# A change to a kernel

A Trainium2 kernel in raw Bass. Each change is traced through the code before it is run; then its result is given, and at the end why.

## The inputs

From the reference program:

~~~python
kernel_name = 'mk_metaformer_d1_conv_nchw1024_r4_504821'
~~~

The reference program's inputs, by name, type and shape:

~~~text
x: float32 [8, 256, 16, 16]
L0_conv_w1: float32 [8, 8]
L0_conv_b1: float32 [8]
L0_conv_gn_gamma: float32 [8]
L0_conv_gn_beta: float32 [8]
L0_conv_w_dw: float32 [8, 1, 3, 3]
L0_conv_b_dw: float32 [8]
L0_conv_w_pw: float32 [8, 8]
L0_conv_b_pw: float32 [8]
L0_conv_w_fp: float32 [8, 8]
L0_conv_b_fp: float32 [8]
L0_ffn_Wg: float32 [256, 8]
L0_ffn_W1: float32 [8, 256, 1024]
L0_ffn_b1: float32 [8, 1024]
L0_ffn_W2: float32 [8, 1024, 256]
L0_ffn_b2: float32 [8, 256]
~~~

## The kernel

This version passes the check below. Parts that the changes do not touch are left out, as marked.

~~~python
from contextlib import ExitStack
import numpy as np
import concourse.bass as bass
from concourse import mybir
ALU = mybir.AluOpType
ACT = mybir.ActivationFunctionType
AX_X = mybir.AxisListType.X
F32 = mybir.dt.float32
F16 = mybir.dt.float16
I32 = mybir.dt.int32
U32 = mybir.dt.uint32
P = 128
B, C, H, W = 8, 256, 16, 16
PX = H * W
NTOK = B * PX
NBLK = NTOK // P
CG = 8
HALVES = C // P
NT = B * HALVES
# ... lines 20 to 25 stand in the diff
TILES = SLOTS_MOST // P + E - 1
TCOL = TILES + 1
TROWS = NTOK + P
EPS_C, EPS_G = 1e-6, 1e-5
XS, WS, HS = 64.0, 256.0, 16.0
PIECE = DC * F
EXPERT = 4 * PIECE
EARLY = 4
NSTG = 2
# ... lines 35 to 39 left out
def _columns(widths):
    at, out = 0, {}
    for name, n in widths:
        out[name] = slice(at, at + n)
        at += n
# ... lines 45 to 51 stand in the diff
                      ("bpwrow", P), ("wg", HALVES * E), ("b1e", E * FC)])
def build(nc, x_tok, x_chan, const, const16, params, w1, w2, b2, out):
    with ExitStack() as ctx:
        def sb(name, shape, dt=F32):
            return ctx.enter_context(nc.sbuf_tensor(name, shape, dt))
# ... lines 57 to 64 stand in the diff
        xln_pad = late[:, o:o + NT * PAD * PAD].rearrange("p (t h w) -> p t h w", h=PAD, w=PAD)
# ... lines 66 to 74 stand in the diff
        o += NT * NF
# ... lines 76 to 82 stand in the diff
        par = sb("par", [P, NPAR])
        b2c = sb("b2c", [P, E * C], F16)
# ... lines 85 to 96 stand in the diff
        pay = view(3200, 2 * NBLK * 2 * TCOL).rearrange("p (a k v i) -> p a k v i", a=2, k=NBLK, v=2)
        hot = xt[:, :, :].rearrange("p k c -> p (k c)").rearrange("p (a k r) -> p a k r", a=2, r=P)
        xg = view(0, UNROLL * C, F16).rearrange("p (s n) -> p s n", s=UNROLL)
# ... lines 100 to 105 left out
        mv = sb("mv", [P, NBLK, 2])
        rstd = sb("rstd", [P, NBLK])
# ... lines 108 to 116 stand in the diff
        rc = sb("rc", [P, NT, H + W])
        gbn6 = sb("gbn6", [P, NT, 6])
# ... lines 119 to 126 stand in the diff
        s2s = sb("s2s", [NT, 2, 16])
        s2c = sb("s2c", [P, NT])
        coef = sb("coef", [P, NT])
        bterm = sb("bterm", [P, NT])
        bias = sb("bias", [P, NT])
        fm = sb("fm", [P, NT, H])
        tmv = sb("tmv", [P, NBLK, 2])
        trs = sb("trs", [P, NBLK])
# ... lines 135 to 148 left out
        texp = sb("texp", [P, TCOL], I32)
        idx = sb("idx", [P, TCOL], I32)
# ... lines 151 to 158 stand in the diff
        def y_ps(s):
            return ps[:, 5 + s, :]
# ... lines 161 to 173 stand in the diff
        eps_set = sem("eps_set")
        var_c = sem("var_c")
# ... lines 176 to 178 left out
        var_t = sem("var_t")
        dev_t = sem("dev_t")
        tr_done = sem("tr_done")
        tr_copied = sem("tr_copied")
        dft_done = sem("dft_done")
        sq_done = sem("sq_done")
        mag_done = sem("mag_done")
# ... lines 186 to 192 stand in the diff
        gated_done = sem("gated_done")
        small_ready = sem("small_ready")
        small_mm = sem("small_mm")
        exp_in = sem("exp_in")
# ... lines 197 to 202 stand in the diff
        zt_done = sem("zt_done")
        t_done = sem("t_done")
        xn_done = sem("xn_done")
        xhi_done = sem("xhi_done")
        xlo_done = sem("xlo_done")
        logit_mm = sem("logit_mm")
# ... lines 209 to 215 left out
        b2_done = sem("b2_done")
        b2_zero = sem("b2_zero")
# ... lines 218 to 231 left out
        def wpiece(n, part):
            at = (n // 2) * EXPERT
# ... lines 234 to 242 stand in the diff
        xn_dram = xn_rows[0:NTOK, :].rearrange("(k p) c -> p k c", p=P)
        x_dram = x_tok.rearrange("(k p) c -> p k c", p=P)
        col = lambda name, k=0: par[:, PAR[name].start + k:PAR[name].start + k + 1]
        cc = lambda name: cst[:, CONST[name]]
        inner = lambda t0, n: xln_pad[:, t0:t0 + n, 1:1 + H, 1:1 + W]
# ... lines 248 to 257 left out
        def _(sp):
            sp.dma_start(x_t := xt[:, 0:4, :], x_dram[:, 0:4, :]).then_inc(x_in[0], 16)
            sp.dma_start(par[:, :], params).then_inc(const_in, 16)
            sp.dma_start(cst[:, :], const).then_inc(const_in, 16)
# ... lines 262 to 316 stand in the diff
            for s in range(2):
                pool.wait_ge(xn_out[s], 16 * (B // 2))
# ... lines 319 to 330 left out
            def add(j, n):
# ... lines 332 to 339 left out
                nc.gpsimd.indirect_dma_start(
                    out=out, out_offset=bass.IndirectOffsetOnAxis(
                        ap=idxc[:, UNROLL + s:UNROLL + s + 1].bitcast(U32), axis=0),
                    in_=yb[:, s, :], in_offset=None, compute_op=ALU.add).then_inc(add_out, 16)
# ... lines 344 to 355 left out
        def _(act):
            pieces = [0]
# ... lines 358 to 368 stand in the diff
                nc.scalar.activation(dst, var, ACT.Sqrt, bias=eps[:, 0:1]).then_inc(done, 1)
            act.wait_ge(eps_set, 1)
# ... lines 371 to 377 stand in the diff
                    deviation(rstd[:, 2 * b + 4:2 * b + 6], mv[:, 2 * b + 4:2 * b + 6, 1], eps_c, dev_c)
                act.wait_ge(tr_done, b + 1)
                nc.scalar.activation(inner(2 * b, 2), ps[:, b % 2, :].rearrange("p (t h w) -> p t h w", t=2, w=W),
                                     ACT.Copy).then_inc(tr_copied, 1)
                for t in (2 * b, 2 * b + 1):
# ... lines 383 to 427 stand in the diff
                split_hi()
            act.wait_ge(table_done, 1)
            def step(j, n):
# ... lines 431 to 435 left out
                for f in range(FC):
                    a = nc.scalar.activation(hid[:, s, f * P:(f + 1) * P], h_ps(s)[:, f * P:(f + 1) * P],
                                             ACT.Gelu_apprx_tanh,
                                             bias=par[:, bass.ds(e * FC + (PAR["b1e"].start + f), 1)],
                                             scale=1.0 / (XS * WS))
# ... lines 441 to 443 left out
        def _(pe):
            ident = cc("ident")
            dft = cc("dft").rearrange("p (c n) -> p c n", c=DC)
# ... lines 447 to 452 left out
            for b in range(B):
                pe.wait_ge(ln_done, b + 1)
                if b >= 2:
                    pe.wait_ge(tr_copied, b - 1)
# ... lines 457 to 460 left out
                m.then_inc(tr_done, 1)
                for a in range(HALVES):
                    t = 2 * b + a
# ... lines 464 to 508 stand in the diff
                if b >= 2:
                    pe.wait_ge(t_done, b - 1)
                pe.wait_ge(z_done, 2 * b + 2)
# ... lines 512 to 521 left out
                if b == B - 1:
                    m.then_inc(logit_mm, 1)
# ... lines 524 to 548 left out
            m.then_inc(table_mm, 1)
# ... lines 550 to 556 stand in the diff
                pe.wait_ge(g_in[g], 16 * (j + n // UNROLL) + 16)
# ... lines 558 to 563 left out
            def step(j, n):
# ... lines 565 to 574 left out
                for f in range(FC):
                    for c in range(DC if one else 0):
                        dst = h_ps(s)[:, f * P:(f + 1) * P]
# ... lines 578 to 597 left out
                    pe.matmul(y_ps(s)[:, 0:C], c16[:, C16["bias"]], b2c[:, bass.ds(e2 * C, C)],
                              start=False, stop=True).then_inc(l2_mm, 1)
# ... lines 600 to 605 left out
        def _(dve):
            v = nc.vector
            steps = [0]
            def link(ins):
# ... lines 610 to 622 stand in the diff
                                       in1=row.unsqueeze(1).broadcast_to([P, P // CG, CG]), op=ALU.mult)
            dve.wait_ge(const_in, 48)
            v.memset(eps_c, EPS_C)
            v.memset(eps_g, EPS_G).then_inc(eps_set, 1)
            v.memset(ones_row[:, :], 1.0)
            v.memset(w1d[:, :], 1.0 / C).then_inc(small_ready, 1)
            s1row, e1, m1 = prow[:, 0:CG], prow[:, 2 * CG:3 * CG], pcol[:, 0:1]
            link(v.tensor_reduce(out=m1, in_=par[:, PAR["betarow"]], axis=AX_X, op=ALU.max))
            v.tensor_scalar(prow[:, CG:2 * CG], par[:, PAR["betarow"]], m1, None, ALU.subtract).then_inc(exp_in, 1)
            def stats_c(b):
                if b % 2 == 0:
                    dve.wait_ge(x_in[b // 2], 16)
                for k in (2 * b, 2 * b + 1):
                    ins = v.bn_stats(bn6[:, k, :], xt[:, k, :])
                link(ins)
                for k in (2 * b, 2 * b + 1):
                    ins = v.bn_aggr(mv[:, k, :], bn6[:, k, :])
                ins.then_inc(var_c, 1)
            def norm_c(b):
                dve.wait_ge(dev_c, b + 1)
                link(v.reciprocal(rstd[:, 2 * b:2 * b + 2], rstd[:, 2 * b:2 * b + 2]))
                for k in (2 * b, 2 * b + 1):
# ... lines 645 to 655 stand in the diff
                    dve.wait_ge(spare_set, 32)
                v.scalar_tensor_tensor(out=mag[:, t, :], in0=sq[:, t % 2, 0:NF], scalar=TINY, in1=sq[:, t % 2, NF:2 * NF],
                                       op0=ALU.max, op1=ALU.add).then_inc(mag_done, 1)
            for b in range(3):
# ... lines 660 to 672 stand in the diff
            link(v.tensor_scalar(s1row, e1, pcol[:, 2:3], None, ALU.mult))
            v.tensor_tensor(out=prow[:, 3 * CG:4 * CG], in0=s1row, in1=par[:, PAR["wpw"]], op=ALU.mult)
            link(v.tensor_tensor(out=prow[:, 4 * CG:5 * CG], in0=s1row, in1=cc("own"), op=ALU.mult))
            vcol, s1col = pcol[:, 3:4], pcol[:, 4:5]
            v.tensor_reduce(out=vcol, in_=prow[:, 3 * CG:4 * CG], axis=AX_X, op=ALU.add)
            link(v.tensor_reduce(out=s1col, in_=prow[:, 4 * CG:5 * CG], axis=AX_X, op=ALU.add))
            v.tensor_scalar(pcol[:, 5:14], par[:, PAR["wdw"]], vcol, None, ALU.mult)
# ... lines 680 to 687 stand in the diff
                v.tensor_tensor(out=wgc[:, a, :], in0=par[:, PAR["wg"].start + a * E:PAR["wg"].start + (a + 1) * E],
                                in1=ps[:, 5, 0:E], op=ALU.subtract)
            diag(w1d[:, :], par[:, PAR["w1"]]).then_inc(small_ready, 1)
            diag(wpwd[:, :], par[:, PAR["wpw"]])
            link(v.tensor_reduce(out=prow[:, 5 * CG:6 * CG], in_=par[:, PAR["wfp"]].rearrange("p (o c) -> p o c", c=CG),
                                 axis=AX_X, op=ALU.add))
            diag(wfpd[:, :], prow[:, 5 * CG:6 * CG])
            for b in range(2, B):
# ... lines 696 to 709 stand in the diff
            v.tensor_tensor(out=r3[:, :, 2:3], in0=tot[:, :].unsqueeze(2), in1=rc[:, :, 0:1], op=ALU.subtract)
            for n, c in ((0, W - 1), (1, 0)):
                v.tensor_copy(q3[:, :, 1, n:n + 1], rc[:, :, H + c:H + c + 1])
                for d, r in ((0, H - 1), (2, 0)):
                    ins = v.tensor_tensor(out=q3[:, :, d, n:n + 1], in0=rc[:, :, H + c:H + c + 1],
# ... lines 715 to 723 left out
            v.tensor_scalar(dwm[:, :], dwm[:, :], 1.0 / PX, col("bdw"), ALU.mult, ALU.add).then_inc(small_ready, 1)
# ... lines 725 to 730 left out
            logits = ps[0:NT, 5, 128:256].rearrange("p (g c) -> p g c", c=CG)
            row = lambda n: s2r[:, n, :].rearrange("p (g c) -> p g c", c=CG)
# ... lines 733 to 740 stand in the diff
            for t in range(NT):
# ... lines 742 to 746 left out
            link(v.bn_stats(gbn6[:, NT - 1, :], gated[:, NT - 1, :]))
# ... lines 748 to 755 stand in the diff
            link(v.reciprocal(s2s[:, 0, :], s2s[:, 1, :]))
            v.tensor_tensor(out=row(2), in0=row(1), in1=wide(0), op=ALU.mult).then_inc(small_ready, 1)
# ... lines 758 to 761 left out
            link(v.tensor_tensor(out=coef[:, :], in0=s2c[:, :], in1=grs[:, :], op=ALU.mult))
            link(v.tensor_tensor(out=bterm[:, :], in0=coef[:, :], in1=gmv[:, :, 0], op=ALU.mult))
# ... lines 764 to 775 stand in the diff
                                in1=sig[:, t % 2, :].rearrange("p (h w) -> p h w", w=W), op=ALU.mult).then_inc(z_done, 1)
            def add_x(b):
                dve.wait_ge(zt_done, b + 1)
                v.tensor_tensor(out=xt[:, 2 * b:2 * b + 2, :], in0=ps[:, 2 + b % 2, :].rearrange("p (k c) -> p k c", c=C),
                                in1=xt[:, 2 * b:2 * b + 2, :], op=ALU.add).then_inc(t_done, 1)
            def stats_t(b):
                dve.wait_ge(t_done, b + 1)
                for k in (2 * b, 2 * b + 1):
                    ins = v.bn_stats(bn6[:, k, :], xt[:, k, :])
                link(ins)
                for k in (2 * b, 2 * b + 1):
                    ins = v.bn_aggr(tmv[:, k, :], bn6[:, k, :])
                ins.then_inc(var_t, 1)
            def norm_t(b):
                dve.wait_ge(dev_t, b + 1)
                link(v.reciprocal(trs[:, 2 * b:2 * b + 2], trs[:, 2 * b:2 * b + 2]))
                link(v.tensor_scalar(trs64[:, 2 * b:2 * b + 2], trs[:, 2 * b:2 * b + 2], XS, None, ALU.mult))
                for k in (2 * b, 2 * b + 1):
                    if k >= 2:
                        dve.wait_ge(xlo_done, k - 1)
                        dve.wait_ge(xhi_done, k - 1)
                    v.tensor_scalar(xn[:, k % 2, :], xt[:, k, :], tmv[:, k, 0:1], trs64[:, k:k + 1],
                                    ALU.subtract, ALU.mult).then_inc(xn_done, 1)
                for k in (2 * b, 2 * b + 1):
# ... lines 800 to 816 stand in the diff
                                 in1=trs[:, :].unsqueeze(2).broadcast_to([P, NBLK, E]), op=ALU.mult))
            dve.wait_ge(dve_step, steps[0])
# ... lines 819 to 825 left out
            link(v.tensor_tensor(out=cmp_gt, in0=cmp_gt, in1=cmp_eq, op=ALU.add))
            link(v.tensor_reduce(out=rank[:, :, :], in_=cmp_gt, axis=AX_X, op=ALU.add))
# ... lines 828 to 833 stand in the diff
            link(v.tensor_tensor(out=over, in0=cnt[:, :].unsqueeze(2).broadcast_to([P, E, NBLK]),
                                 in1=cc("steps").unsqueeze(1).broadcast_to([P, E, NBLK]), op=ALU.is_gt))
            link(v.tensor_reduce(out=tcnt[:, 0, :], in_=over, axis=AX_X, op=ALU.add))
            low = view(2176 + E * NBLK, E * E).rearrange("p (e j) -> p e j", j=E)
            link(v.tensor_tensor(out=low, in0=cc("before").rearrange("p (e j) -> p e j", j=E),
                                 in1=tcnt[:, 0, :].unsqueeze(1).broadcast_to([P, E, E]), op=ALU.mult))
# ... lines 840 to 846 left out
            for a in range(TOP_K):
                v.tensor_tensor(out=picked[:, a, 0], in0=pick[:, a], in1=slot[:, :, :], op=ALU.mult)
                ins = v.tensor_tensor(out=picked[:, a, 1], in0=pick[:, a], in1=sgl[:, :, :], op=ALU.mult)
# ... lines 850 to 855 left out
            v.tensor_copy(slotf[:, 0], sloti[:, 1])
# ... lines 857 to 862 stand in the diff
                                in1=slotf[:, 1, a, :].unsqueeze(2).broadcast_to([P, NBLK, P]), op=ALU.is_equal)
                link(v.tensor_tensor(out=pay[:, a, :, 0, :], in0=cc("tiles").unsqueeze(1).broadcast_to([P, NBLK, TCOL]),
# ... lines 865 to 870 left out
            link(v.tensor_tensor(out=texpf[:, :, :], in0=cc("tiles").unsqueeze(2).broadcast_to([P, TCOL, E]),
# ... lines 872 to 879 stand in the diff
            def rows_T(j, n):
# ... lines 881 to 885 left out
            def halves(j, n):
# ... lines 887 to 892 left out
                v.scalar_tensor_tensor(out=hlo[:, s, :], in0=hid[:, s, :], scalar=HS, in1=hhi[:, s, :],
                                       op0=ALU.mult, op1=ALU.subtract).then_inc(h_done, 1)
            def scaled(j, n):
# ... lines 896 to 900 left out
                v.tensor_scalar(yb[:, s, :], y_ps(s)[:, C:2 * C], gate, None, ALU.mult).then_inc(ylo_done, 1)
                dve.wait_ge(ylo_done, i + 1)
                v.scalar_tensor_tensor(out=yb[:, s, :], in0=y_ps(s)[:, 0:C], scalar=gate, in1=yb[:, s, :],
                                       op0=ALU.mult, op1=ALU.add).then_inc(y_done, 1)
# ... lines 905 to 917 left out
def _constants():
# ... lines 919 to 930 left out
    c[:, CONST["tiles"]] = np.arange(TCOL)
    c[:, CONST["before"]] = (np.arange(E)[None, :] < np.arange(E)[:, None]).ravel()
# ... lines 933 to 938 stand in the diff
    quarter = np.round(turns * 4 * 4).astype(int) % 16
# ... lines 940 to 946 stand in the diff
    h[:, C16["ones"]] = 1
    h[:, C16["bias"]] = HS
    return c, h
def kernel(**inputs):
# ... lines 951 to 969 left out
    arrays = {
        "x_tok": np.ascontiguousarray(x.reshape(B, C, PX).transpose(0, 2, 1).reshape(NTOK, C)),
# ... lines 972 to 978 stand in the diff
    out = nc.dram_tensor("out", (TROWS, C), F32, kind="ExternalOutput").ap()
# ... lines 980 to 983 left out
~~~

## The check

Each version is built for the chip and then run in the instruction-level simulator with its race detector on. The run must end, and the outputs must be finite and agree with the reference within bounds. A version can fail by a data race, a semaphore race, a deadlock, NaN or inf, wrong values, a read of memory that it has not written, or a refusal by the build. The simulator fills memory that was never written with NaN and refuses most reads of bytes that still belong to an earlier tile. The race detector takes semaphore waits and drains, with what follows from them, as order. Queue order serves between TensorE's matmuls and transposes, except in the row-tile case below; on another engine it does not order a compute instruction's write after an earlier compute instruction's read, whatever the distance. It also counts as data races, when nothing orders them, two engines on one PSUM bank and 32-partition quadrant, reads included; two matmuls from different row tiles of one tiling mode into one bank and quadrant; and two Pool instructions in which different Q7 cores both read or both write the same 16 partitions, the cores being counted from each operand's start partition. A wait on an engine's compute instruction covers its earlier compute instructions. Most reads of SBUF or PSUM bytes last written under another tensor's name are refused, padding included.

## Change 1, to the kernel above

~~~diff
--- before.py
+++ after.py
@@ -20,6 +20,8 @@
 PAD = H + 2
 KW = W // 2 + 1
 NF = H * KW
+NMIX = 2 * NF + H + W
+TAPS = 3
 E, F, TOP_K = 8, 1024, 2
 DC, FC = C // P, F // P
 SLOTS_MOST = NTOK * TOP_K
@@ -45,7 +47,7 @@
     return out, at
 CONST, NCONST = _columns([("ident", P), ("blocks", P), ("resize", H), ("own", CG), ("iota", P),
                           ("tiles", TCOL), ("before", E * E), ("steps", NBLK), ("token", NBLK),
-                          ("spare", 1), ("dft", DC * 2 * NF)])
+                          ("spare", 1), ("spread", P), ("dft", DC * NMIX)])
 C16, NC16 = _columns([("ident", P), ("earlier", P), ("ones", P), ("bias", P)])
 PAR, NPAR = _columns([("w1", CG), ("wpw", CG), ("wdw", 9), ("b1", 1), ("gamma", 1), ("beta", 1),
                       ("bdw", 1), ("bpw", 1), ("bfp", 1), ("betarow", CG), ("wfp", CG * CG),
@@ -57,8 +59,9 @@
         def sem(name):
             return ctx.enter_context(nc.semaphore(name))
         xn_rows = nc.dram_tensor("xn_rows", [TROWS, 2 * C], F16, kind="Internal").ap()
-        wt = sb("wt", [P, E * EXPERT], F16)
+        wt = sb("wt", [P, E * EXPERT + NSTG * 2 * PIECE], F16)
         late = wt[:, EARLY * EXPERT:].bitcast(F32)
+        stg = late[:, 2 * (E - EARLY) * PIECE:].rearrange("p (s n) -> p s n", n=PIECE)
         xln_tok = late[:, 0:NBLK * C].rearrange("p (k c) -> p k c", c=C)
         x_cm = late[:, 0:NT * PX].rearrange("p (t n) -> p t n", n=PX)
         o = NBLK * C
@@ -66,9 +69,8 @@
         o += NT * PAD * PAD
         gated = late[:, o:o + NT * PX].rearrange("p (t n) -> p t n", n=PX)
         z = gated
-        b2f = late[0:2, o:o + E * C]
-        b2hi = late[0:2, o + E * C:o + E * C * 3 // 2].bitcast(F16)
-        b2lo = late[0:2, o + E * C * 3 // 2:o + 2 * E * C].bitcast(F16)
+        b2f = late[:, o:o + E * C]
+        b2hi = late[:, o + E * C:o + E * C * 3 // 2].bitcast(F16)
         o += NT * PX
         mag = late[:, o:o + NT * NF].rearrange("p (t n) -> p t n", n=NF)
         zrow = late[:, o:o + C].bitcast(F16)
@@ -76,7 +78,6 @@
         sg = late[:, o:o + NT * (H + W)].rearrange("p (t n) -> p t n", n=H + W)
         o += NT * (H + W)
         xt = sb("xt", [P, NBLK, C])
-        stg = sb("stg", [P, NSTG, PIECE])
         fb = sb("fb", [P, 6144])
         cst = sb("cst", [P, NCONST])
         c16 = sb("c16", [P, NC16], F16)
@@ -85,12 +86,13 @@
         def view(at, n, dt=F32):
             v = fb[:, at:at + n]
             return v if dt is F32 else v.bitcast(dt)
-        tapw = view(0, 9 * P).rearrange("p (k m) -> p k m", m=P)
-        coefw = view(1152, NT * P).rearrange("p (t m) -> p t m", m=P)
-        rf = view(3200, 2 * 512).rearrange("p (s n) -> p s n", s=2)
-        sq = view(4224, 2 * 2 * NF).rearrange("p (s n) -> p s n", s=2)
-        sig = view(4800, 2 * PX).rearrange("p (s n) -> p s n", s=2)
-        xn = view(5312, 2 * C).rearrange("p (s n) -> p s n", s=2)
+        tapw = view(1024, TAPS * 96).rearrange("p (k m) -> p k m", m=96)
+        coefw = view(1312, 4 * P).rearrange("p (t m) -> p t m", m=P)
+        shifted = view(1824, 2 * 512).rearrange("p (s n) -> p s n", s=2)
+        rf = view(2848, 2 * 512).rearrange("p (s n) -> p s n", s=2)
+        sq = view(3872, 2 * 2 * NF).rearrange("p (s n) -> p s n", s=2)
+        sig = view(4448, 2 * PX).rearrange("p (s n) -> p s n", s=2)
+        xn = view(4960, 2 * C).rearrange("p (s n) -> p s n", s=2)
         xrow = view(0, 1024, F16).rearrange("p (b k n) -> p b k n", b=2, k=2)
         cmp_gt = view(1152, NBLK * E * E).rearrange("p (k e j) -> p k e j", e=E, j=E)
         cmp_eq = view(2176, NBLK * E * E).rearrange("p (k e j) -> p k e j", e=E, j=E)
@@ -108,9 +110,9 @@
         eps = sb("eps", [P, 2])
         eps_c, eps_g = eps[:, 0:1], eps[:, 1:2]
         ones_row = sb("ones_row", [1, NT])
-        w1d = view(5824, P)
+        w1d = view(5472, P)
         wpwd = sb("wpwd", [P, P])
-        wfpd = view(5952, P)
+        wfpd = view(5600, P)
         prow = sb("prow", [P, 16 * CG])
         pcol = sb("pcol", [P, 32])
         wgc = sb("wgc", [P, HALVES, E])
@@ -119,8 +121,8 @@
         gmv = sb("gmv", [P, NT, 2])
         grs = sb("grs", [P, NT])
         tot = sb("tot", [P, NT])
-        r3 = sb("r3", [P, NT, 3])
-        q3 = sb("q3", [P, NT, 3, 2])
+        r3 = view(5728, NT * 3).rearrange("p (t a) -> p t a", a=3)
+        q3 = view(5776, NT * 6).rearrange("p (t a b) -> p t a b", a=3, b=2)
         s9 = late[:, o:o + NT * 9].rearrange("p (t a b) -> p t a b", a=3, b=3)
         dwm = sb("dwm", [P, NT])
         s2r = sb("s2r", [NT, 4, P])
@@ -151,8 +153,7 @@
         idxc = sb("idxc", [P, UNROLL + 2], I32)
         gates = sb("gates", [P, TCOL])
         ps = ctx.enter_context(nc.psum_tensor("ps", [P, 8, 512], F32))
-        WB = [6, 7, 0, 1]
-        GB = [4, 7]
+        QB, WB = [6, 7], [0, 1]
         xT_ps = ps[:, 0, 0:256].bitcast(F16)
         def h_ps(s):
             return ps[:, 1 + 2 * s:3 + 2 * s, :].rearrange("p b n -> p (b n)")
@@ -161,13 +162,17 @@
         const_in = sem("const_in")
         x_in = [sem(f"x_in{i}") for i in range(4)]
         stg_in = [sem(f"stg_in{i}") for i in range(NSTG)]
+        raw_in = [sem(f"raw_in{i}") for i in range(2 * (E - EARLY))]
         b2_in = sem("b2_in")
+        b2_step = sem("b2_step")
         xcm_in = sem("xcm_in")
         spare_set = sem("spare_set")
         t_out = sem("t_out")
         xn_out = [sem(f"xn_out{i}") for i in range(2)]
         hi_done = sem("hi_done")
+        scaled_done = sem("scaled_done")
         lo_done = sem("lo_done")
+        lo_odd = sem("lo_odd")
         dve_step = sem("dve_step")
         pad_zero = sem("pad_zero")
         ln_done = sem("ln_done")
@@ -186,7 +191,6 @@
         root_done = sem("root_done")
         fm_done = sem("fm_done")
         rf_done = sem("rf_done")
-        rc_done = sem("rc_done")
         gate_mm = sem("gate_mm")
         gate_sig = sem("gate_sig")
         gate_row = sem("gate_row")
@@ -197,6 +201,8 @@
         exp_done = sem("exp_done")
         tapw_done = sem("tapw_done")
         coef_done = sem("coef_done")
+        taps_mm = sem("taps_mm")
+        shift_done = sem("shift_done")
         map_done = sem("map_done")
         sig_done = sem("sig_done")
         z_done = sem("z_done")
@@ -234,9 +240,11 @@
             if n % 2 == 0:
                 return wt[:, at + part * PIECE:at + (part + 1) * PIECE]
             return wt[:, at + 2 * PIECE:at + EXPERT].rearrange("p (f v d) -> p f v d", f=FC, v=2)[:, :, part, :]
+        def raw(n):
+            k = n - 2 * EARLY
+            return stg[:, n % NSTG, :] if k < 0 else late[:, (k + NSTG) * PIECE:(k + NSTG + 1) * PIECE]
         def staged(n):
-            v = stg[:, n % NSTG, :]
-            return v if n % 2 == 0 else v.rearrange("p (f d) -> p f d", f=FC)
+            return raw(n) if n % 2 == 0 else raw(n).rearrange("p (f d) -> p f d", f=FC)
         w1_dram = w1.rearrange("e (c p) f -> e p c f", p=P)
         w2_dram = w2.rearrange("e (c p) d -> e p c d", p=P)
         out_rows = out[0:NTOK, :].rearrange("(k p) c -> p k c", p=P)
@@ -262,55 +270,89 @@
             sp.dma_start(c16[:, :], const16).then_inc(const_in, 16)
             for q in range(1, 4):
                 sp.dma_start(xt[:, 4 * q:4 * q + 4, :], x_dram[:, 4 * q:4 * q + 4, :]).then_inc(x_in[q], 16)
-            sp.dma_start(b2f, b2).then_inc(b2_in, 16)
+            for row in (0, 32):
+                sp.dma_start(b2f[row:row + 1, :], b2).then_inc(b2_in, 16)
             sp.wait_ge(b2_zero, 2)
             sp.dma_start(xn_rows[NTOK:TROWS, :], zrow).then_inc(spare_set, 16)
             sp.dma_start(out[NTOK:TROWS, :], zrow.bitcast(F32)).then_inc(spare_set, 16)
-            def load_piece(n):
+            def load(n, arrived):
+                src = (w1_dram if n % 2 == 0 else w2_dram)[n // 2]
+                dst = raw(n).rearrange("p (c f) -> p c f", c=DC if n % 2 == 0 else FC)
+                sp.dma_start(dst, src).then_inc(arrived, 16)
+            def free(n):
+                sp.wait_ge(hi_done, n + 1)
+                sp.wait_ge(lo_odd if n % 2 else lo_done, n // 2 + 1)
+            for n in range(2 * EARLY):
                 if n >= NSTG:
-                    sp.wait_ge(hi_done, n - NSTG + 1)
-                    sp.wait_ge(lo_done, n - NSTG + 1)
-                src = (w1_dram if n % 2 == 0 else w2_dram)[n // 2]
-                dst = stg[:, n % NSTG, :].rearrange("p (c f) -> p c f", c=DC if n % 2 == 0 else FC)
-                sp.dma_start(dst, src).then_inc(stg_in[n % NSTG], 16)
-            for n in range(2 * EARLY):
-                load_piece(n)
-            sp.wait_ge(dft_done, NT)
-            sp.wait_ge(tr_done, B)
-            sp.dma_start(x_cm, x_chan.rearrange("b (a p) n -> p (b a) n", p=P)).then_inc(xcm_in, 16)
-            for n in range(2 * EARLY, 2 * EARLY + NSTG):
-                load_piece(n)
-            for b in range(B):
-                sp.wait_ge(t_done, b + 1)
-                sp.dma_start(out_rows[:, 2 * b:2 * b + 2, :], xt[:, 2 * b:2 * b + 2, :]).then_inc(t_out, 16)
-                sp.wait_ge(xhi_done, 2 * b + 2)
-                sp.wait_ge(xlo_done, 2 * b + 2)
-                sp.dma_start(xn_dram[:, 2 * b:2 * b + 2, :], xrow[:, b % 2]).then_inc(xn_out[b % 2], 16)
-            for n in range(2 * EARLY + NSTG, 2 * E):
-                load_piece(n)
+                    free(n - NSTG)
+                load(n, stg_in[n % NSTG])
+                if n == NSTG:
+                    sp.wait_ge(dft_done, NT)
+                    sp.wait_ge(tr_done, B)
+                    sp.dma_start(x_cm, x_chan.rearrange("b (a p) n -> p (b a) n", p=P)).then_inc(xcm_in, 16)
+            for n in range(2 * E - NSTG, 2 * E):
+                free(n - 2 * (E - EARLY))
+                load(n, raw_in[n - 2 * EARLY])
+            for b in range(B + 2):
+                if b < B:
+                    sp.wait_ge(t_done, b + 1)
+                    sp.dma_start(out_rows[:, 2 * b:2 * b + 2, :], xt[:, 2 * b:2 * b + 2, :]).then_inc(t_out, 16)
+                if b >= 2:
+                    sp.wait_ge(xhi_done, 2 * b - 2)
+                    sp.wait_ge(xlo_done, 2 * b - 2)
+                    sp.dma_start(xn_dram[:, 2 * b - 4:2 * b - 2, :], xrow[:, b % 2]).then_inc(xn_out[b % 2], 16)
+                if b == B - 1:
+                    sp.wait_ge(logit_mm, 1)
+                    for k in range(2 * (E - EARLY) - NSTG):
+                        load(2 * EARLY + k, raw_in[k])
         @block.gpsimd
         def _(pool):
             nc.gpsimd.memset(late[:, NBLK * C:NBLK * C + NT * PAD * PAD], 0.0).then_inc(pad_zero, 1)
             nc.gpsimd.memset(b2c[:, :], 0.0).then_inc(b2_zero, 1)
             nc.gpsimd.memset(zrow, 0.0).then_inc(b2_zero, 1)
+            nc.gpsimd.memset(shifted[0:96], 0.0).then_inc(pad_zero, 1)
+            g = nc.gpsimd
+            pool.wait_ge(b2_in, 32)
+            pool.wait_ge(b2_zero, 2)
+            pool.wait_ge(pad_zero, 2)
+            g.tensor_scalar(b2c[0:1, :], b2f[0:1, :], WS, None, ALU.mult).then_inc(b2_step, 1)
+            pool.wait_ge(b2_step, 1)
+            g.tensor_scalar(b2hi[32:33, :], b2f[32:33, :], WS, None, ALU.mult).then_inc(b2_step, 1)
+            pool.wait_ge(b2_step, 2)
+            g.tensor_scalar(b2f[32:33, :], b2f[32:33, :], WS, None, ALU.mult).then_inc(b2_step, 1)
+            pool.wait_ge(b2_step, 3)
+            g.tensor_tensor(out=b2c[32:33, :], in0=b2f[32:33, :], in1=b2hi[32:33, :], op=ALU.subtract)\
+                .then_inc(b2_done, 1)
+            def split_lo(n):
+                if n == 0:
+                    pool.wait_ge(b2_done, 1)
+                pool.wait_ge(scaled_done, n // 2 + 1)
+                g.tensor_tensor(out=wpiece(n, 1), in0=staged(n), in1=wpiece(n, 0), op=ALU.subtract)\
+                    .then_inc(lo_done, 1)
+            split_lo(0)
+            split_lo(2)
             for t in range(NT):
                 pool.wait_ge(gate_sig, t // CG + 1)
                 if t == 0:
                     pool.wait_ge(tr_copied, B)
-                    pool.wait_ge(b2_done, 1)
-                nc.gpsimd.tensor_tensor(
+                g.tensor_tensor(
                     out=gated[:, t].rearrange("p (h w) -> p h w", w=W), in0=xln_pad[:, t, 1:1 + H, 1:1 + W],
                     in1=sg[:, t, 0:H].unsqueeze(2).broadcast_to([P, H, W]), op=ALU.mult).then_inc(gate_row, 1)
             for u in range(NT // 2):
-                pool.wait_ge(fm_done, 1)
+                if u == 0:
+                    pool.wait_ge(fm_done, 1)
                 if u >= 2:
                     pool.wait_ge(map_done, u - 1)
                 for s in range(2):
                     t = 2 * u + s
-                    nc.gpsimd.tensor_tensor(
+                    g.tensor_tensor(
                         out=rf[:, u % 2, s * PX:(s + 1) * PX].rearrange("p (i j) -> p i j", j=W),
                         in0=cc("resize").unsqueeze(2).broadcast_to([P, H, W]),
                         in1=fm[:, t, :].unsqueeze(1).broadcast_to([P, H, W]), op=ALU.mult).then_inc(rf_done, 1)
+                if u in (1, 3):
+                    split_lo(3 + u)
+            for n in range(2 * EARLY, 2 * E, 2):
+                split_lo(n)
             pool.wait_ge(table_done, 1)
             pool.wait_ge(spare_set, 32)
             pool.wait_ge(t_out, 16 * B)
@@ -358,11 +400,20 @@
             def split_hi():
                 n = pieces[0]
                 pieces[0] += 1
-                act.wait_ge(stg_in[n % NSTG], 16 * (n // NSTG + 1))
-                if n == 2 * EARLY:
+                if n < 2 * EARLY:
+                    act.wait_ge(stg_in[n % NSTG], 16 * (n // NSTG + 1))
+                else:
+                    act.wait_ge(raw_in[n - 2 * EARLY], 16)
+                k = n - 2 * EARLY
+                if k >= NSTG:
+                    act.wait_ge(lo_odd if k % 2 else lo_done, n // 2)
+                elif k >= 0:
                     act.wait_ge(logit_mm, 1)
                     act.wait_ge(zt_done, B)
                 nc.scalar.activation(wpiece(n, 0), staged(n), ACT.Copy, scale=WS).then_inc(hi_done, 1)
+                if n % 2 == 0:
+                    act.wait_ge(hi_done, n + 1)
+                    nc.scalar.activation(raw(n), raw(n), ACT.Copy, scale=WS).then_inc(scaled_done, 1)
             act.wait_ge(exp_in, 1)
             nc.scalar.activation(prow[:, 2 * CG:3 * CG], prow[:, CG:2 * CG], ACT.Exp).then_inc(exp_done, 1)
             def deviation(dst, var, eps, done):
@@ -371,7 +422,7 @@
             for b in range(2):
                 act.wait_ge(var_c, b + 1)
                 deviation(rstd[:, 2 * b:2 * b + 2], mv[:, 2 * b:2 * b + 2, 1], eps_c, dev_c)
-            act.wait_ge(pad_zero, 1)
+            act.wait_ge(pad_zero, 2)
             for b in range(B):
                 if b + 2 < B:
                     act.wait_ge(var_c, b + 3)
@@ -383,45 +434,65 @@
                     act.wait_ge(dft_done, t + 1)
                     if t >= 2:
                         act.wait_ge(mag_done, t - 1)
+                    nc.scalar.activation(rc[:, t, :], ps[:, 2 + t % 2, 2 * NF:NMIX], ACT.Copy)
                     nc.scalar.activation(sq[:, t % 2, :], ps[:, 2 + t % 2, 0:2 * NF], ACT.Square).then_inc(sq_done, 1)
+                if b % 2 == 1 and b > 1:
+                    split_hi()
+            def shift(u):
+                act.wait_ge(taps_mm, u + 1)
+                if u >= 2:
+                    act.wait_ge(map_done, u - 1)
+                for r in range(TAPS):
+                    q = slice(32 * r, 32 * r + 32)
+                    src, dst, n = max(r - 1, 0), max(1 - r, 0), H - abs(r - 1)
+                    a = nc.scalar.activation(
+                        shifted[q, u % 2, :].rearrange("p (t h w) -> p t h w", t=2, w=W)[:, :, dst:dst + n, :],
+                        ps[q, QB[u % 2], :].rearrange("p (t h w) -> p t h w", t=2, w=W)[:, :, src:src + n, :],
+                        ACT.Copy)
+                a.then_inc(shift_done, 1)
+            act.wait_ge(gate_mm, 1)
             for g in range(2):
-                act.wait_ge(gate_mm, g + 1)
                 n = NT // 2
                 nc.scalar.activation(sg[:, g * n:(g + 1) * n, :],
-                                     ps[:, GB[g], 0:256].rearrange("p (t n) -> p t n", t=n),
+                                     ps[:, 4, g * 256:(g + 1) * 256].rearrange("p (t n) -> p t n", t=n),
                                      ACT.Sigmoid, bias=col("b1"), scale=1.0 / H).then_inc(gate_sig, 1)
-            for _ in range(2):
-                split_hi()
             act.wait_ge(mag_done, NT)
             nc.scalar.activation(mag, mag, ACT.Sqrt).then_inc(root_done, 1)
-            for _ in range(4):
-                split_hi()
+            shift(0)
+            shift(1)
+            split_hi()
             act.wait_ge(var_g, 1)
             deviation(grs[:, :], gmv[:, :, 1], eps_g, dev_g)
             act.wait_ge(exp_in, 2)
             nc.scalar.activation(s2r[:, 1, :], s2r[:, 0, :], ACT.Exp).then_inc(exp_done, 1)
-            for _ in range(2):
-                split_hi()
-            for t in range(NT):
-                act.wait_ge(map_done, t // 2 + 1)
-                if t == 0:
-                    act.wait_ge(coef_done, NT + 1)
-                if t >= 2:
-                    act.wait_ge(z_done, t - 1)
-                u = t // 2
-                nc.scalar.activation(sig[:, t % 2, :], ps[:, WB[u % 4], (t % 2) * PX:(t % 2 + 1) * PX],
-                                     ACT.Sigmoid, bias=bias[:, t:t + 1]).then_inc(sig_done, 1)
-            for k in range(NBLK):
-                b = k // 2
-                if k % 2 == 0:
-                    for n in ((0, 1) if k == 0 else (b + 1,)):
-                        if n < B:
-                            act.wait_ge(var_t, n + 1)
-                            deviation(trs[:, 2 * n:2 * n + 2], tmv[:, 2 * n:2 * n + 2, 1], eps_g, dev_t)
-                act.wait_ge(xn_done, k + 1)
-                if k % 2 == 0 and b >= 2:
-                    act.wait_ge(xn_out[b % 2], 16 * (b // 2))
-                nc.scalar.activation(xrow[:, b % 2, k % 2, 0:C], xn[:, k % 2, :], ACT.Copy).then_inc(xhi_done, 1)
+            def sigmoids(u):
+                act.wait_ge(map_done, u + 1)
+                for t in (2 * u, 2 * u + 1):
+                    if t == 0:
+                        act.wait_ge(coef_done, 5)
+                    if t >= 2:
+                        act.wait_ge(z_done, t - 1)
+                    nc.scalar.activation(sig[:, t % 2, :], ps[:, WB[u % 2], (t % 2) * PX:(t % 2 + 1) * PX],
+                                         ACT.Sigmoid, bias=bias[:, t:t + 1]).then_inc(sig_done, 1)
+            def rows_hi(b):
+                for k in (2 * b, 2 * b + 1):
+                    act.wait_ge(xn_done, k + 1)
+                    if k % 2 == 0 and b >= 2:
+                        act.wait_ge(xn_out[b % 2], 16 * (b // 2))
+                    nc.scalar.activation(xrow[:, b % 2, k % 2, 0:C], xn[:, k % 2, :], ACT.Copy).then_inc(xhi_done, 1)
+            for u in range(B + 4):
+                if u + 2 < B:
+                    shift(u + 2)
+                if u < B:
+                    sigmoids(u)
+                if u in (3, 5, 7, 9):
+                    act.wait_ge(var_t, u - 1)
+                    for n in (u - 3, u - 2):
+                        deviation(trs[:, 2 * n:2 * n + 2], tmv[:, 2 * n:2 * n + 2, 1], eps_g, dev_t)
+                if u >= 4:
+                    rows_hi(u - 4)
+                if u < 4:
+                    split_hi()
             act.wait_ge(logit_done, 1)
             nc.scalar.activation(sgl[:, :, :], lg[:, :, :], ACT.Sigmoid).then_inc(sigl_done, 1)
             for _ in range(2 * (E - EARLY)):
@@ -464,45 +535,48 @@
                     if t >= 2:
                         pe.wait_ge(sq_done, t - 1)
                     for k in range(2):
-                        m = pe.matmul(ps[:, 2 + t % 2, 0:2 * NF], xln_tok[:, 2 * b + k, a * P:(a + 1) * P],
+                        m = pe.matmul(ps[:, 2 + t % 2, 0:NMIX], xln_tok[:, 2 * b + k, a * P:(a + 1) * P],
                                       dft[:, k, :], start=(k == 0), stop=(k == 1))
                     m.then_inc(dft_done, 1)
             pe.wait_ge(small_ready, 2)
-            for g in range(2):
-                n = NT // 2
-                pe.wait_ge(rc_done, (g + 1) * B // 2)
-                pe.matmul(ps[:, GB[g], 0:256], w1d[:, :],
-                          rc[:, g * n:(g + 1) * n, :].rearrange("p t n -> p (t n)"),
-                          start=True, stop=True).then_inc(gate_mm, 1)
+            pe.wait_ge(sq_done, NT)
+            pe.matmul(ps[:, 4, :], w1d[:, :], rc[:, :, :].rearrange("p t n -> p (t n)"),
+                      start=True, stop=True).then_inc(gate_mm, 1)
             pe.wait_ge(tapw_done, 1)
+            pe.wait_ge(tr_copied, B)
             def taps(u):
-                if u >= 4:
-                    pe.wait_ge(sig_done, 2 * (u - 4) + 2)
-                for k in range(9):
-                    m = pe.matmul(ps[:, WB[u % 4], :], tapw[:, k, :],
-                                  xln_pad[:, 2 * u:2 * u + 2, k // 3:k // 3 + H, k % 3:k % 3 + W],
-                                  start=(k == 0), stop=False)
+                if u >= 2:
+                    pe.wait_ge(shift_done, u - 1)
+                for k in range(TAPS):
+                    m = pe.matmul(ps[0:96, QB[u % 2], :], tapw[:, k, :],
+                                  xln_pad[:, 2 * u:2 * u + 2, 1:1 + H, k:k + W],
+                                  start=(k == 0), stop=(k == TAPS - 1))
+                m.then_inc(taps_mm, 1)
             def rest(u):
+                if u >= 2:
+                    pe.wait_ge(sig_done, 2 * u - 2)
+                pe.wait_ge(shift_done, u + 1)
+                pe.matmul(ps[:, WB[u % 2], :], cst[0:96, CONST["spread"]], shifted[0:96, u % 2, :],
+                          start=True, stop=False)
                 pe.wait_ge(rf_done, 2 * u + 2)
-                pe.matmul(ps[:, WB[u % 4], :], wfpd[:, :], rf[:, u % 2, :], start=False, stop=False)
+                pe.matmul(ps[:, WB[u % 2], :], wfpd[:, :], rf[:, u % 2, :], start=False, stop=False)
                 for t in (2 * u, 2 * u + 1):
-                    pe.wait_ge(coef_done, t + 1)
-                    m = pe.matmul(ps[:, WB[u % 4], (t % 2) * PX:(t % 2 + 1) * PX], coefw[:, t, :], gated[:, t, :],
+                    pe.wait_ge(coef_done, t + 1 if t < 4 else t + 2)
+                    m = pe.matmul(ps[:, WB[u % 2], (t % 2) * PX:(t % 2 + 1) * PX], coefw[:, t % 4, :], gated[:, t, :],
                                   start=False, stop=(t % 2 == 1))
                 m.then_inc(map_done, 1)
             taps(0)
+            taps(1)
             pe.wait_ge(small_ready, 3)
             pe.matmul(ps[0:NT, 5, 128:256], dwm[:, :], wpwd[:, :], start=True, stop=False)
             pe.matmul(ps[0:NT, 5, 128:256], ones_row[0:1, 0:NT],
                       par[0:1, PAR["bpwrow"]], start=False, stop=True).then_inc(small_mm, 1)
-            pe.wait_ge(gate_sig, 2)
-            taps(1)
+            taps(2)
+            taps(3)
             pe.wait_ge(small_ready, 4)
             pe.transpose(ps[:, 5, 256:256 + NT], s2r[:, 2, :], ident[0:NT, 0:NT]).then_inc(small_mm, 1)
-            taps(2)
             pe.wait_ge(small_ready, 5)
             pe.matmul(ps[:, 5, 288:288 + NT], cc("blocks"), bterm[:, :], start=True, stop=True).then_inc(small_mm, 1)
-            taps(3)
             def back(b):
                 if b == 0:
                     pe.wait_ge(xcm_in, 16)
@@ -550,7 +624,8 @@
             pe.wait_ge(table_done, 1)
             pe.wait_ge(b2_done, 1)
             pe.wait_ge(hi_done, 2 * E)
-            pe.wait_ge(lo_done, 2 * E)
+            pe.wait_ge(lo_done, E)
+            pe.wait_ge(lo_odd, E)
             ident16 = c16[:, C16["ident"]]
             def turn(j, n):
                 g = n % UNROLL
@@ -610,13 +685,10 @@
                 steps[0] += 1
                 ins.then_inc(dve_step, 1)
                 dve.wait_ge(dve_step, steps[0])
-            pieces = [0]
-            def split_lo():
-                n = pieces[0]
-                pieces[0] += 1
+            def split_lo(n):
                 dve.wait_ge(hi_done, n + 1)
                 v.scalar_tensor_tensor(out=wpiece(n, 1), in0=staged(n), scalar=WS, in1=wpiece(n, 0),
-                                       op0=ALU.mult, op1=ALU.subtract).then_inc(lo_done, 1)
+                                       op0=ALU.mult, op1=ALU.subtract).then_inc(lo_odd, 1)
             def diag(dst, row):
                 return v.tensor_tensor(out=dst.rearrange("p (g c) -> p g c", c=CG),
                                        in0=cc("blocks").rearrange("p (g c) -> p g c", c=CG),
@@ -645,11 +717,6 @@
                     ins = v.tensor_scalar(xln_tok[:, k, :], xt[:, k, :], mv[:, k, 0:1], rstd[:, k:k + 1],
                                           ALU.subtract, ALU.mult)
                 ins.then_inc(ln_done, 1)
-            def sums(b):
-                dve.wait_ge(tr_copied, b + 1)
-                v.tensor_reduce(out=rc[:, 2 * b:2 * b + 2, 0:H], in_=inner(2 * b, 2), axis=AX_X, op=ALU.add)
-                v.tensor_reduce(out=rc[:, 2 * b:2 * b + 2, H:H + W], in_=inner(2 * b, 2).rearrange("p t h w -> p t w h"),
-                                axis=AX_X, op=ALU.add).then_inc(rc_done, 1)
             def power(t):
                 dve.wait_ge(sq_done, t + 1)
                 if t == 0:
@@ -660,13 +727,6 @@
                 stats_c(b)
             for b in range(2):
                 norm_c(b)
-            dve.wait_ge(b2_in, 16)
-            dve.wait_ge(b2_zero, 1)
-            link(v.tensor_scalar(b2hi, b2f, WS, None, ALU.mult))
-            link(v.scalar_tensor_tensor(out=b2lo, in0=b2f, scalar=WS, in1=b2hi, op0=ALU.mult, op1=ALU.subtract))
-            link(v.tensor_scalar(b2lo, b2lo, cst[0:2, 1:2], None, ALU.mult))
-            v.scalar_tensor_tensor(out=b2c[0:2, :], in0=b2hi, scalar=cst[0:2, 0:1], in1=b2lo,
-                                   op0=ALU.mult, op1=ALU.add).then_inc(b2_done, 1)
             dve.wait_ge(exp_done, 1)
             link(v.tensor_reduce(out=pcol[:, 1:2], in_=e1, axis=AX_X, op=ALU.add))
             link(v.reciprocal(pcol[:, 2:3], pcol[:, 1:2]))
@@ -680,8 +740,13 @@
             link(v.tensor_scalar(pcol[:, 14:15], vcol, col("bdw"), None, ALU.mult))
             v.scalar_tensor_tensor(out=pcol[:, 15:16], in0=s1col, scalar=col("bpw"), in1=pcol[:, 14:15],
                                    op0=ALU.mult, op1=ALU.add)
-            for k in range(9):
-                ins = v.tensor_scalar(tapw[:, k, :], cc("blocks"), pcol[:, 5 + k:6 + k], None, ALU.mult)
+            v.memset(tapw, 0.0).then_inc(dve_step, 1)
+            steps[0] += 1
+            dve.wait_ge(dve_step, steps[0])
+            group = cc("blocks")[:, 0:P:CG]
+            for k in range(TAPS * TAPS):
+                ins = v.tensor_scalar(tapw[:, k % TAPS, k // TAPS * 32:k // TAPS * 32 + P // CG], group,
+                                      pcol[:, 5 + k:6 + k], None, ALU.mult)
             ins.then_inc(tapw_done, 1)
             dve.wait_ge(small_mm, 1)
             for a in range(HALVES):
@@ -696,14 +761,14 @@
                 if b + 1 < B:
                     stats_c(b + 1)
                 norm_c(b)
-                sums(b - 2)
                 power(2 * (b - 2))
                 power(2 * (b - 2) + 1)
+                if b == B - 3:
+                    split_lo(1)
             for b in (B - 2, B - 1):
-                sums(b)
                 power(2 * b)
                 power(2 * b + 1)
-            dve.wait_ge(rc_done, B)
+            dve.wait_ge(tr_copied, B)
             link(v.tensor_reduce(out=tot[:, :], in_=rc[:, :, 0:H], axis=AX_X, op=ALU.add))
             v.tensor_copy(r3[:, :, 1:2], tot[:, :].unsqueeze(2))
             v.tensor_tensor(out=r3[:, :, 0:1], in0=tot[:, :].unsqueeze(2), in1=rc[:, :, H - 1:H], op=ALU.subtract)
@@ -733,8 +798,7 @@
             wide = lambda n: s2s[:, n, :].unsqueeze(2).broadcast_to([NT, P // CG, CG])
             link(v.tensor_reduce(out=s2s[:, 0, :], in_=logits, axis=AX_X, op=ALU.max))
             v.tensor_tensor(out=row(0), in0=logits, in1=wide(0), op=ALU.subtract).then_inc(exp_in, 1)
-            split_lo()
-            split_lo()
+            split_lo(3)
             dve.wait_ge(root_done, 1)
             v.tensor_reduce(out=fm[:, :, :], in_=mag.rearrange("p t (i j) -> p t i j", j=KW), axis=AX_X,
                             op=ALU.add).then_inc(fm_done, 1)
@@ -748,8 +812,6 @@
             for t in range(NT):
                 ins = v.bn_aggr(gmv[:, t, :], gbn6[:, t, :])
             ins.then_inc(var_g, 1)
-            for _ in range(4):
-                split_lo()
             dve.wait_ge(dev_g, 1)
             dve.wait_ge(exp_done, 2)
             link(v.tensor_reduce(out=s2s[:, 1, :], in_=row(1), axis=AX_X, op=ALU.add))
@@ -764,12 +826,15 @@
             link(v.scalar_tensor_tensor(out=bterm[:, :], in0=s2c[:, :], scalar=col("beta"), in1=bterm[:, :],
                                         op0=ALU.mult, op1=ALU.subtract))
             v.tensor_scalar(bterm[:, :], bterm[:, :], pcol[:, 15:16], None, ALU.add).then_inc(small_ready, 1)
-            for t in range(NT):
-                v.tensor_scalar(coefw[:, t, :], cc("blocks"), coef[:, t:t + 1], None, ALU.mult).then_inc(coef_done, 1)
+            def weigh(t):
+                if t >= 4:
+                    dve.wait_ge(map_done, t // 2 - 1)
+                v.tensor_scalar(coefw[:, t % 4, :], cc("blocks"), coef[:, t:t + 1], None, ALU.mult).then_inc(coef_done, 1)
+            dve.wait_ge(dve_step, steps[0])
+            for t in range(4):
+                weigh(t)
             dve.wait_ge(small_mm, 4)
             v.tensor_scalar(bias[:, :], ps[:, 5, 288:288 + NT], col("bfp"), None, ALU.add).then_inc(coef_done, 1)
-            split_lo()
-            split_lo()
             def apply_gate(t):
                 dve.wait_ge(sig_done, t + 1)
                 v.tensor_tensor(out=z[:, t, :].rearrange("p (h w) -> p h w", w=W), in0=inner(t, 1)[:, 0],
@@ -800,17 +865,20 @@
                     dve.wait_ge(xhi_done, k + 1)
                     v.tensor_tensor(out=xrow[:, b % 2, k % 2, C:2 * C], in0=xn[:, k % 2, :],
                                     in1=xrow[:, b % 2, k % 2, 0:C], op=ALU.subtract).then_inc(xlo_done, 1)
-            for b in range(B):
-                apply_gate(2 * b)
-                apply_gate(2 * b + 1)
-                if b >= 1:
-                    add_x(b - 1)
-            add_x(B - 1)
-            stats_t(0)
-            for b in range(B):
-                if b + 1 < B:
-                    stats_t(b + 1)
-                norm_t(b)
+            for b in range(B + 4):
+                if b < B:
+                    apply_gate(2 * b)
+                    apply_gate(2 * b + 1)
+                if b + 2 < B:
+                    weigh(2 * b + 4)
+                    weigh(2 * b + 5)
+                if 2 <= b < B + 2:
+                    add_x(b - 2)
+                    stats_t(b - 2)
+                if b >= 4:
+                    norm_t(b - 4)
+                if b in (1, 3):
+                    split_lo(4 + b)
             dve.wait_ge(logit_mm, 1)
             lgv = lg[:, :, :]
             link(v.tensor_tensor(out=lgv, in0=ps[:, 4, 0:NBLK * E].rearrange("p (k e) -> p k e", e=E),
@@ -828,6 +896,7 @@
             v.tensor_scalar(sel16[:, :, :], rank[:, :, :], float(TOP_K), None, ALU.is_lt).then_inc(sel_done, 1)
             for a in range(TOP_K):
                 v.tensor_scalar(pick[:, a], rank[:, :, :], float(a), None, ALU.is_equal)
+            split_lo(2 * EARLY + 1)
             dve.wait_ge(prefix_mm, 1)
             link(v.tensor_copy(cnt[:, :], ps[:, 5, NBLK * E:(NBLK + 1) * E]))
             over = view(2176, E * NBLK).rearrange("p (e k) -> p e k", k=NBLK)
@@ -857,6 +926,7 @@
             link(v.tensor_copy(slotf[:, 1], sloti[:, 2]))
             link(v.tensor_tensor(out=slotf[:, 2], in0=cc("token").unsqueeze(1).broadcast_to([P, 2, NBLK]),
                                  in1=slotf[:, 1], op=ALU.subtract))
+            split_lo(2 * EARLY + 3)
             dve.wait_ge(t_out, 16 * B)
             for a in range(TOP_K):
                 v.tensor_tensor(out=hot[:, a], in0=cc("iota").unsqueeze(1).broadcast_to([P, NBLK, P]),
@@ -872,8 +942,8 @@
                                  in1=tcnt[:, 2, :].unsqueeze(1).broadcast_to([P, TCOL, E]), op=ALU.is_ge))
             link(v.tensor_reduce(out=texpc[:, :], in_=texpf[:, :, :], axis=AX_X, op=ALU.add))
             v.tensor_scalar(texp[:, :], texpc[:, :], float(E - 1), None, ALU.min)
-            for _ in range(2 * (E - EARLY)):
-                split_lo()
+            split_lo(2 * EARLY + 5)
+            split_lo(2 * EARLY + 7)
             dve.wait_ge(table_mm, 1)
             v.tensor_scalar(idx[:, :], ps[:, 7, 0:TCOL], cc("spare"), None, ALU.add)
             v.tensor_scalar(gates[:, :], ps[:, 7, TCOL:2 * TCOL], 1.0 / (WS * HS), None, ALU.mult).then_inc(table_done, 1)
@@ -933,6 +1003,7 @@
     c[:, CONST["steps"]] = P * np.arange(NBLK)
     c[:, CONST["token"]] = P * np.arange(NBLK)[None, :] + p[:, None] - NTOK
     c[:, CONST["spare"]] = NTOK + p[:, None]
+    c[:, CONST["spread"]] = p[:, None] % 32 == p[None, :] // CG
     px = np.arange(PX)
     n = np.arange(NF)
     turns = (np.outer(px // W, n // KW) % H) / H + (np.outer(px % W, n % KW) % W) / W
@@ -940,7 +1011,8 @@
     cos = np.cos(2 * np.pi * np.arange(16) / 16)
     cos[[4, 12]] = 0
     dft = np.concatenate([cos[quarter], cos[(quarter - 4) % 16]], 1) / np.sqrt(PX)
-    c[:, CONST["dft"]] = dft.reshape(DC, P, 2 * NF).transpose(1, 0, 2).reshape(P, -1)
+    dft = np.concatenate([dft, px[:, None] // W == np.arange(H), px[:, None] % W == np.arange(W)], 1)
+    c[:, CONST["dft"]] = dft.reshape(DC, P, NMIX).transpose(1, 0, 2).reshape(P, -1)
     h = np.zeros((P, NC16), np.float16)
     h[:, C16["ident"]] = np.eye(P)
     h[:, C16["earlier"]] = p[:, None] < p[None, :]
@@ -972,7 +1044,7 @@
         "x_chan": np.ascontiguousarray(x.reshape(B, C, PX)),
         "const": const, "const16": const16, "params": par,
         "w1": np.ascontiguousarray(f["W1"]), "w2": np.ascontiguousarray(f["W2"]),
-        "b2": np.ascontiguousarray(np.tile(f["b2"].reshape(1, -1), (2, 1))),
+        "b2": np.ascontiguousarray(f["b2"].reshape(1, -1)),
     }
     nc = bacc.Bacc("TRN2", target_bir_lowering=False, num_devices=1)
     aps = [nc.dram_tensor(k, v.shape, mybir.dt.from_np(v.dtype), kind="ExternalInput").ap() for k, v in arrays.items()]
~~~

### Trace

1. Hunks in diff order.
- Constants: `NMIX`=288+32=320, `TAPS`=3. `CONST` gains `spread`, and `dft` widens.
- `wt` grows by NSTG*2*PIECE f16; `stg` becomes its tail. `b2f`/`b2hi` span all partitions and `b2lo` is gone.
- `fb` views move: `tapw`, `coefw` (4 slots), `rf`, `sq`, `sig`, `xn`, `w1d`, `wfpd`; `shifted` is added. `r3`/`q3` move into `fb`.
- Banks: `QB`=[6,7], `WB`=[0,1]; the gate uses bank 4.
- Semaphores: `raw_in`, `b2_step`, `scaled_done`, `lo_odd`, `taps_mm` and `shift_done` are added; `rc_done` is removed.
- SP: new load order, and output stores lag by two.
- Pool: b2 split and even `split_lo`. ACT: interleaved `split_hi`, `rc` copies, `shift`.
- PE: wider dft, three taps on 96 partitions, a spread matmul. DVE: odd `split_lo`, no `sums`, `weigh`, merged final loop.
- Host: `spread`, dft extra columns, one-row `b2`.

2. Space. PIECE=2*1024=2048, so the `wt` growth is 2*2*2048*2=16384 bytes per partition. The removed `stg` was 2*2048*4=16384 bytes. These cancel. `r3` and `q3` leave their own tensors. `spread` adds 512 bytes, and the dft adds 2*32*4=256 bytes. Growth is small.

3. Do the `late` regions collide with `stg`? `xln_tok` is 0..4096, `xln_pad` 4096..9280, `gated` 9280..13376, `mag` 13376..15680, `sg` 15680..16192 and `s9` 16192..16336. `stg` begins at 2*4*2048=16384. No overlap.

4. Do the `fb` views collide? `tapw` is 1024..1312, `coefw` ..1824, `shifted` ..2848, `rf` ..3872, `sq` ..4448, `sig` ..4960, `xn` ..5472, `w1d` ..5600, `wfpd` ..5728, `r3` ..5776, `q3` ..5872. They are consecutive and below 6144.

5. The b2 path. Two loads raise `b2_in` to 32, and Pool waits 32 and `b2_zero` 2. Its four operations are separated by `b2_step` 1, 2, 3 and end in `b2_done`. Pool's `split_lo(0)` waits `b2_done` before `gated` is written over `b2f`. Ordered.

6. `dft` matmul: N=320 fp32 is 1280 bytes, inside one bank. ACT copies columns 288..320 to `rc`, then squares 0..288 with `sq_done`. PE waits `sq_done` t-1 before reusing the bank. The copy precedes the Square on ACT, and a wait on an engine's compute instruction covers its earlier compute instructions. Closed.

7. Early split producers. On ACT, the loop over b ends with `if b % 2 == 1 and b > 1:` then `split_hi()`. The calls are b=3: n=0; b=5: n=1; b=7: n=2. Each raises `hi_done` by 1. For even n there is also the in-place scale, after a wait on `hi_done`.

8. SP side of those calls. n=0 and n=1 load with no `free`. n=2 needs `free(0)`: `hi_done`>=1 and `lo_done`>=1. Pool's `split_lo(0)` waits `b2_done` and `scaled_done` 1, both available after ACT b=3. SP then loads n=2 and waits `dft_done` 16. The data for n=1 does not depend on this, so SP blocks nothing yet.

9. The DVE consumer. Its loop is `for b in range(2, B):` with `power(2 * (b - 2))`, `power(2 * (b - 2) + 1)`, then `if b == B - 3: split_lo(1)`. B=8, so this is at b=5. `split_lo(1)` begins with `dve.wait_ge(hi_done, n + 1)`, a wait for 2. Can ACT have issued its second `split_hi` by then?

10. Hand run of DVE. Before the loop there are `stats_c` 0..2 and `norm_c` 0..1, with no `power`. Trip b=2: powers 0, 1 (`mag_done`=2). b=3: powers 2, 3 (4). b=4: powers 4, 5 (6). b=5: `stats_c(6)`, `norm_c(5)`, powers 6, 7 (8), then the wait `hi_done`>=2.

11. Hand run of ACT. Each trip squares t=2b and 2b+1, and from t=2 it first runs `act.wait_ge(mag_done, t - 1)`.
- b=3: t=6, 7 need `mag_done` 5, 6, reached at DVE b=4. `split_hi` n=0 gives `hi_done`=1.
- b=4: t=8, 9 need 7, 8, reached by powers 6, 7 in DVE trip b=5.
- b=5: t=10 needs `mag_done`>=9. Its ninth increment is `power(8)`, which DVE runs in trip b=6.
`split_hi` n=1 stands after t=10 and t=11 in this same ACT trip.

12. The cycle: DVE at `split_lo(1)` waits for `hi_done` 2. ACT, which alone raises it, waits at t=10 for `mag_done` 9. DVE, which alone raises that, is held at `split_lo(1)`. Could some other increment break it? `mag_done` is raised only in `power`, once per call. `hi_done` is raised only by the activation in `split_hi`; the Pool b2 work uses `b2_step`, and the in-place scale uses `scaled_done`. The lines between the DVE loop head and `split_lo(1)` and the whole ACT loop body are printed. No escape is found.

13. Does the DVE reach that point on every schedule? `norm_c(5)` needs `dev_c` 6, issued in ACT trip b=3 (`2 * b + 4` gives blocks 10, 11), after `var_c` 6 from `stats_c(5)`, done in DVE trip b=4. ACT b=3 needs `mag_done` 6 for its squares, also from trip b=4. So both engines advance to the cycle. All waits are on fixed counts, so timing changes nothing.

14. Remaining places, briefly. For k>=2, `wpiece(8+k)` overwrites the region of `raw(8+k-2)`, and `act.wait_ge(lo_odd if k % 2 else lo_done, n // 2)` covers the reader. `coefw` reuse at t=4 waits `map_done` 1, which covers its reads at t=0, 1. `coef_done` becomes 5 with `bias`, and PE accounts for it by `t + 2`. The `shifted` pad is zeroed under `pad_zero` 2. `logit_mm` before the late loads covers `gated` and `xln_pad`. Nothing here fails earlier.

15. Weighing. The only fault found is certain: ACT stops before t=10 and DVE stops at `split_lo(1)`. PE, Pool and SP then starve behind them: SP waits for `dft_done` 16, and PE needs `sq_done` beyond 10. No race was found in what runs before it. The forecast is that the run never ends, reported as a deadlock.

Verdict before the run: it deadlocks (chance of passing: 3 in 100).

### Result

The version deadlocked.

~~~text
DeadlockException: Deadlock detected!
simulate(): machine quiescent with 20 timeline(s) still parked — deadlock:
  core 0 I-160: parked on SemWait { wait: SyncWait { sync_type: semaphore, id: 123, ant_name: Some("scaled_done"), wait_mode: sem_ge_imm, wait_value: Some(2), wait_reg: None }, receive_overhead_ns: 35 }
  core 0 I-1630: parked on SemWait { wait: SyncWait { sync_type: semaphore, id: 128, ant_name: Some("ln_done"), wait_mode: sem_ge_imm, wait_value: Some(7), wait_reg: None }, receive_overhead_ns: 12 }
  core 0 I-537: parked on SemWait { wait: SyncWait { sync_type: semaphore, id: 130, ant_name: Some("var_c"), wait_mode: sem_ge_imm, wait_value: Some(8), wait_reg: None }, receive_overhead_ns: 8 }
  core 0 I-5681: parked on SemWait { wait: SyncWait { sync_type: semaphore, id: 122, ant_name: Some("hi_done"), wait_mode: sem_ge_imm, wait_value: Some(2), wait_reg: None }, receive_overhead_ns: 7 }
[cut]
~~~

## Trying a fix

Step 12 found it. The message fits: I-5681 is parked on `hi_done` 2, the wait of `split_lo(1)`; I-537 on `var_c` 8, ACT's trip b=5, even before `mag_done` 9. Both come from DVE trip b=6, so `split_lo(1)` must follow that trip's powers. The list is cut.

~~~diff
--- before.py
+++ after.py
@@ -764,5 +764,5 @@
                 power(2 * (b - 2))
                 power(2 * (b - 2) + 1)
-                if b == B - 3:
+                if b == B - 2:
                     split_lo(1)
             for b in (B - 2, B - 1):
~~~

In trip b=6, `stats_c(7)` gives `var_c` 8 and powers 8 and 9 give `mag_done` 10, all that ACT needs for t=10, t=11 and `split_hi` n=1. Piece 1 is loaded with no `free`, and its slot is reloaded only after `lo_odd` 1. The later splits were followed and no second cycle appeared. The risk is the never-reached second half, with its left-out PE loop, where a race or wrong values could have been hidden. Chance of passing: 82 in 100.

The patched version passed the check.

The run confirms that the cycle is gone and that no later one appears; the patched version was not run on a chip. The patch cures the fault and keeps `split_lo(1)` inside the loop, one trip later. "all that ACT needs for t=10, t=11" is false: `tr_done` 6, `dft_done` 11 and 12 and the load of piece 1 are needed too. PE raises the first three without anything from DVE trip b=6: the message finds it past them, at `ln_done` 7. The forecast's doubt about the PE loop rests on left-out lines.

## Why change 1 failed

A wait may stand in an engine's stream only if no increment that the other engine needs first comes after it. The rule comes from the code: each engine's own stream issues the increment that the other awaits after its blocked wait. The Trainium skill names an unsatisfiable set of semaphore waits as a cause of hangs, so a chip would be expected to hang too. The earlier kernel had no split inside this loop.

The trace in hindsight. The forecast was right: DVE and ACT hold each other, with DVE at `split_lo(1)`, though ACT's half is not the wait that step 12 names. Steps 9 to 11 decided it.

Step 12 is false in "waits at t=10 for `mag_done` 9". ACT stops earlier in the same trip, at `var_c` 8 with 7 raised. The `mag_done` 9 wait would also have blocked, later in the trip.

Step 15 is false in "PE needs `sq_done` beyond 10". With t=8 and t=9 squared, `sq_done` is 10, which meets PE's waits of 9 and 10 for t=10 and t=11. PE then stops at `ln_done` 7, as printed, ahead of its wait for `sq_done` 11 at t=12.

Step 1 is false in "output stores lag by two". The stores to `out_rows` are still issued for block pair `b` after `t_done` `b + 1`, and only the stores to `xn_dram` lag by two trips.

The patched version settles that the layouts and `coefw` reuse cleared in steps 3 to 14 meet the check, and so do the lagged `xn_dram` stores, which the trace did not examine.

To carry over. When a cross-engine wait is moved into a software-pipelined loop, list every wait the other engine meets before the awaited increment, prefetch waits such as `var_c` with `b + 3` first, and find the trip of this loop that feeds each.
